# Attention score ring cut from three PSUM banks to two, with the freed bank made a second bank for the miscellaneous PE tasks

A Trainium2 kernel in raw Bass, reviewed for correctness before it was run.

## The reference

~~~python
import numpy as np
import jax
import jax.numpy as jnp
def _softmax(x, axis=-1):
    return jax.nn.softmax(x, axis=axis)
def _gelu(x):
    return jax.nn.gelu(x, approximate=True)
def _silu(x):
    return jax.nn.silu(x)
def _sigmoid(x):
    return jax.nn.sigmoid(x)
def _layernorm(x, axis=-1, eps=1e-05):
    m = jnp.mean(x, axis=axis, keepdims=True)
    v = jnp.var(x, axis=axis, keepdims=True)
    return (x - m) / jnp.sqrt(v + eps)
def _scatter_add(tgt, idx, src, axis=0):
    return tgt.at[idx].add(src)
def _segment_sum(src, seg, n):
    return jax.ops.segment_sum(src, seg, n)
kernel_name = 'mk_audio_tower_d1_tok_audfeat512_r4_606d0a'
def setup_inputs(seed: int=0):
    np.random.seed(seed)
    _w = jnp.asarray
    def _rec_inputs():
        import jax
        import jax.numpy as jnp
        _rk = jax.random.key(seed)
        x = -3.53888e-05 + 1.00021 * jax.random.normal(jax.random.fold_in(_rk, 1), (16, 750, 23), jnp.float32)
        return x
    x = _rec_inputs()
    def _L0_tok_setup():
        import jax, jax.numpy as jnp
        import numpy as np
        CONTEXT = 5
        DILATION = 1
        BN_EPS = 1e-05
        def _tdnn_forward(x, W, b, gamma, beta):
            B, T, D = x.shape
            L = T - (CONTEXT - 1) * DILATION
            frames = jnp.stack([jax.lax.dynamic_slice_in_dim(x, k * DILATION, L, axis=1) for k in range(CONTEXT)], axis=2)
            patches = frames.reshape(B, L, CONTEXT * D)
            y = jnp.einsum('blf,of->blo', patches, W) + b
            y = jax.nn.relu(y)
            mean = jnp.mean(y, axis=(0, 1))
            var = jnp.var(y, axis=(0, 1))
            y = (y - mean) * jax.lax.rsqrt(var + BN_EPS) * gamma + beta
            return y
        key = jax.random.key(seed)
        k1, k2, k3 = jax.random.split(key, 3)
        B, T, D, O = (64, 1024, 23, 128)
        x = jax.random.normal(k1, (B, T, D), dtype=jnp.float32)
        fan_in = D * CONTEXT
        bound = 1.0 / np.sqrt(fan_in)
        W = jax.random.uniform(k2, (O, fan_in), dtype=jnp.float32, minval=-bound, maxval=bound)
        b = jax.random.uniform(k3, (O,), dtype=jnp.float32, minval=-bound, maxval=bound)
        gamma = jnp.ones((O,), dtype=jnp.float32)
        beta = jnp.zeros((O,), dtype=jnp.float32)
        return {'x': x, 'W': W, 'b': b, 'gamma': gamma, 'beta': beta}
    _L0_tok_all = _L0_tok_setup()
    _L0_tok_in = {k: v for k, v in _L0_tok_all.items() if k in ('W', 'b', 'gamma', 'beta')}
    del _L0_tok_all
    def _L0_attn_setup():
        import jax, jax.numpy as jnp
        import numpy as np
        N_HEAD = 8
        def _split_heads(x, n_head):
            b, s, c = x.shape
            return x.reshape(b, s, n_head, c // n_head).transpose(0, 2, 1, 3)
        key = jax.random.key(seed)
        ks = jax.random.split(key, 5)
        D = 128
        q = jax.random.normal(ks[0], (2, 1024, D), dtype=jnp.float32)
        s = 0.02
        Wq = jax.random.normal(ks[1], (D, D), dtype=jnp.float32) * s
        Wk = jax.random.normal(ks[2], (D, D), dtype=jnp.float32) * s
        Wv = jax.random.normal(ks[3], (D, D), dtype=jnp.float32) * s
        Wo = jax.random.normal(ks[4], (D, D), dtype=jnp.float32) * s
        z = jnp.zeros((D,), dtype=jnp.float32)
        return {'q': q, 'Wq': Wq, 'bq': z, 'Wk': Wk, 'bk': z, 'Wv': Wv, 'bv': z, 'Wo': Wo, 'bo': z}
    _L0_attn_all = _L0_attn_setup()
    _L0_attn_in = {k: v for k, v in _L0_attn_all.items() if k in ('Wq', 'bq', 'Wk', 'bk', 'Wv', 'bv', 'Wo', 'bo')}
    del _L0_attn_all
    def _L0_ffn_setup():
        import jax, jax.numpy as jnp
        import numpy as np
        B, S, D = (8, 1024, 128)
        H = 512
        O = 128
        E = 8
        TOP_K = 1
        key = jax.random.key(seed)
        ks = jax.random.split(key, 8)
        sc = 0.02
        return {'x': jax.random.normal(ks[0], (B, S, D), dtype=jnp.float32), 'Wr': jax.random.normal(ks[1], (D, E), dtype=jnp.float32) * sc, 'br': jnp.zeros((E,), dtype=jnp.float32), 'W1': jax.random.normal(ks[2], (E, D, H), dtype=jnp.float32) * sc, 'b1': jnp.zeros((E, H), dtype=jnp.float32), 'W2': jax.random.normal(ks[3], (E, H, O), dtype=jnp.float32) * sc, 'b2': jnp.zeros((E, O), dtype=jnp.float32)}
    _L0_ffn_all = _L0_ffn_setup()
    _L0_ffn_in = {k: v for k, v in _L0_ffn_all.items() if k in ('Wr', 'br', 'W1', 'b1', 'W2', 'b2')}
    del _L0_ffn_all
    return {'x': x, 'L0_tok_W': _L0_tok_in['W'], 'L0_tok_b': _L0_tok_in['b'], 'L0_tok_gamma': _L0_tok_in['gamma'], 'L0_tok_beta': _L0_tok_in['beta'], 'L0_attn_Wq': _L0_attn_in['Wq'], 'L0_attn_bq': _L0_attn_in['bq'], 'L0_attn_Wk': _L0_attn_in['Wk'], 'L0_attn_bk': _L0_attn_in['bk'], 'L0_attn_Wv': _L0_attn_in['Wv'], 'L0_attn_bv': _L0_attn_in['bv'], 'L0_attn_Wo': _L0_attn_in['Wo'], 'L0_attn_bo': _L0_attn_in['bo'], 'L0_ffn_Wr': _L0_ffn_in['Wr'], 'L0_ffn_br': _L0_ffn_in['br'], 'L0_ffn_W1': _L0_ffn_in['W1'], 'L0_ffn_b1': _L0_ffn_in['b1'], 'L0_ffn_W2': _L0_ffn_in['W2'], 'L0_ffn_b2': _L0_ffn_in['b2']}
def reference(x, L0_tok_W, L0_tok_b, L0_tok_gamma, L0_tok_beta, L0_attn_Wq, L0_attn_bq, L0_attn_Wk, L0_attn_bk, L0_attn_Wv, L0_attn_bv, L0_attn_Wo, L0_attn_bo, L0_ffn_Wr, L0_ffn_br, L0_ffn_W1, L0_ffn_b1, L0_ffn_W2, L0_ffn_b2):
    import jax
    import jax.numpy as jnp
    def _L0_tok_ref(x, W, b, gamma, beta):
        import jax, jax.numpy as jnp
        import numpy as np
        CONTEXT = 5
        DILATION = 1
        BN_EPS = 1e-05
        def _tdnn_forward(x, W, b, gamma, beta):
            B, T, D = x.shape
            L = T - (CONTEXT - 1) * DILATION
            frames = jnp.stack([jax.lax.dynamic_slice_in_dim(x, k * DILATION, L, axis=1) for k in range(CONTEXT)], axis=2)
            patches = frames.reshape(B, L, CONTEXT * D)
            y = jnp.einsum('blf,of->blo', patches, W) + b
            y = jax.nn.relu(y)
            mean = jnp.mean(y, axis=(0, 1))
            var = jnp.var(y, axis=(0, 1))
            y = (y - mean) * jax.lax.rsqrt(var + BN_EPS) * gamma + beta
            return y
        return _tdnn_forward(x, W, b, gamma, beta)
    def _L0_attn_ref(q, Wq, bq, Wk, bk, Wv, bv, Wo, bo):
        import jax, jax.numpy as jnp
        import numpy as np
        N_HEAD = 8
        def _split_heads(x, n_head):
            b, s, c = x.shape
            return x.reshape(b, s, n_head, c // n_head).transpose(0, 2, 1, 3)
        qp = _split_heads(q @ Wq.T + bq, N_HEAD)
        kp = _split_heads(q @ Wk.T + bk, N_HEAD)
        vp = _split_heads(q @ Wv.T + bv, N_HEAD)
        dh = qp.shape[-1]
        scale = 1.0 / jnp.sqrt(jnp.asarray(dh, dtype=qp.dtype))
        scores = jnp.einsum('bhqd,bhkd->bhqk', qp, kp) * scale
        probs = jax.nn.softmax(scores, axis=-1)
        attn = jnp.einsum('bhqk,bhkd->bhqd', probs, vp)
        b, h, s, _ = attn.shape
        merged = attn.transpose(0, 2, 1, 3).reshape(b, s, h * dh)
        return merged @ Wo.T + bo
    def _L0_ffn_ref(x, Wr, br, W1, b1, W2, b2):
        import jax, jax.numpy as jnp
        import numpy as np
        B, S, D = (8, 1024, 128)
        H = 512
        O = 128
        E = 8
        TOP_K = 1
        b, s, d = x.shape
        xf = x.reshape(-1, d)
        router_logits = xf @ Wr + br
        topk_logits, topk_idx = jax.lax.top_k(router_logits, TOP_K)
        topk_gates = jax.nn.softmax(topk_logits, axis=1)
        out = jnp.zeros((xf.shape[0], O), dtype=x.dtype)
        for k in range(TOP_K):
            idx_k = topk_idx[:, k]
            gate_k = topk_gates[:, k:k + 1]
            for e in range(E):
                h = jax.nn.relu(xf @ W1[e] + b1[e])
                oe = h @ W2[e] + b2[e]
                mask = (idx_k == e)[:, None]
                out = out + jnp.where(mask, gate_k * oe, 0.0)
        return out.reshape(b, s, O)
    h = _L0_tok_ref(x, L0_tok_W, L0_tok_b, L0_tok_gamma, L0_tok_beta)
    h = h + _L0_attn_ref(_layernorm(h, axis=-1), L0_attn_Wq, L0_attn_bq, L0_attn_Wk, L0_attn_bk, L0_attn_Wv, L0_attn_bv, L0_attn_Wo, L0_attn_bo)
    h = h + _L0_ffn_ref(_layernorm(h, axis=-1), L0_ffn_Wr, L0_ffn_br, L0_ffn_W1, L0_ffn_b1, L0_ffn_W2, L0_ffn_b2)
    return h
_drawn_inputs = setup_inputs
def setup_inputs(seed=0):
    import zlib
    import numpy as np
    out = dict(_drawn_inputs(seed))
    spreads = {'L0_tok_gamma': (1.0, 0.2),
     'L0_tok_beta': (0.0, 0.1),
     'L0_attn_bq': (0.0, 0.8),
     'L0_attn_bk': (0.0, 0.8),
     'L0_attn_bv': (0.0, 0.342),
     'L0_attn_bo': (0.0, 0.1),
     'L0_ffn_br': (0.0, 0.1),
     'L0_ffn_b1': (0.0, 0.285),
     'L0_ffn_b2': (0.0, 0.1)}
    factors = {'L0_attn_Wq': 8.0, 'L0_attn_Wk': 8.0, 'L0_attn_Wv': 6.776}
    for name, (base, spread) in spreads.items():
        noise = np.random.default_rng([zlib.crc32(name.encode()), seed]).standard_normal(out[name].shape)
        drawn = base * np.exp(spread * noise) if base else spread * noise
        out[name] = jnp.asarray(drawn.astype(out[name].dtype))
    for name, factor in factors.items():
        out[name] = (out[name] * factor).astype(out[name].dtype)
    return out
~~~

## The kernel before

This version passed the check below.

Parts that the change does not touch are left out, as marked.

~~~python
import concourse.bass as bass
from concourse import mybir
from contextlib import ExitStack
def audio_tower(
    nc: bass.Bass,
    x_t: bass.AP,
    tok_w: bass.AP,
    tok_b: bass.AP,
    gamma: bass.AP,
    beta: bass.AP,
    wq: bass.AP,
    bq: bass.AP,
    wk: bass.AP,
    bk: bass.AP,
    wv: bass.AP,
    bv: bass.AP,
    wo: bass.AP,
    bo: bass.AP,
    wr: bass.AP,
    br: bass.AP,
    w1: bass.AP,
    b1: bass.AP,
# ... lines 23 to 25 left out
):
# ... lines 27 to 29 left out
    ALU = mybir.AluOpType
    ACT = mybir.ActivationFunctionType
    AX = mybir.AxisListType
    FEAT, B, T = x_t.shape
    TAPS, D = tok_w.shape
    CONTEXT = TAPS // FEAT
    L = T - CONTEXT + 1
    HALF = L // 2
    H = 8
    DH = D // H
    NT = -(-L // D)
    LP = NT * D
    LAST = L - (NT - 1) * D
    GH = 4
    QUAD = 32
    E, _, HID = w1.shape
    JH = HID // D
    EPS = 1e-5
    SCALE = DH ** -0.5
    NTOK = B * L
    CAP = (-(-NTOK // D) + 1) * D
    DEAD = E * CAP
    SLOTS = (NTOK + E * (D - 1)) // D + 1
    ROUND = 6
    assert SLOTS <= 128
    FAR = 1 << 20
    ROW = 2 * D + 4
    ID, GATE = 2 * D, 2 * D + 1
    Q_PARTS = (0, 0, 1, 1, 0, 2)
    K_PARTS = (0, 1, 0, 1, 2, 0)
    KR = len(Q_PARTS) * DH
    KM = KR + 2
    STEPS = H * 2 * NT
    PASS = NT * GH
    GROUPS = STEPS // GH
    LEAD = 60
    PARTS = 1
    WEIGH_AT = (7, 11, 15, 19, 23, 27)
    OUT_AT = 4
    LN1_AT = (22, 23, 24, 26, 27, 28)
    LN2_AT = (42, 43, 44, 46, 47, 48)
    T_AT, INV_AT, MULT_AT, BACK_AT = (54, 57, 5, 8), (60, 11), (62, 13), (16, 19)
    ROUTE_AT = (59, 60, 61, 62, 63, 64)
    RANK_AT = (82, 83, 86, 87, 88)
    SCATTER_AT = (0, 3, 6, 9, 12, 15)
    N_ST, N_MX, N_P = 3, 3, 3
    WIDE = 16
    CHUNKS = ((0, 1), (1, 3), (3, 6), (6, 9), (9, 12), (12, B))
    SPAN = B * T - (CONTEXT - 1)
    q_dram = nc.dram_tensor("q_parts_dram", (D, 3, L), bf16).ap()
    k_dram = nc.dram_tensor("k_parts_dram", (D, 3, L), bf16).ap()
    rows_dram = nc.dram_tensor("routed_rows_dram", (DEAD + D, ROW), fp32).ap()
    out_rows = out.rearrange("b t d -> (b t) d")
    ctx = ExitStack()
    with ctx:
        def sb(name, shape, dt=fp32):
            return ctx.enter_context(nc.sbuf_tensor(name, shape, dt))
        def sem(name):
            return ctx.enter_context(nc.semaphore(name))
        seq = sb("seq", [128, B * LP])
        RING, QW = N_P * GH * HALF, H * LP // 2
        arena = sb("arena", [128, RING + 2 * QW + 2 * LP])
        patches = arena[0:TAPS, 0:SPAN]
        p_ring = arena[:, 0:RING]
        probs = p_ring.rearrange("p (n j t) -> p n j t", n=N_P, j=GH)
        q_rows = [arena[0:KM, RING + QW * n:RING + QW * (n + 1)].bitcast(bf16).rearrange("p (h t) -> p h t", h=H)
                  for n in range(2)]
# ... lines 97 to 166 left out
        W_ALL = B1 + JH
        w_sb = seq[:, 0:E * W_ALL].rearrange("p (e n) -> p e n", e=E)
        W_LAST = -(-E * W_ALL // LP)
# ... lines 170 to 172 left out
        lane = sb("lane", [128, 1])
        tiles_i = sb("tiles_i", [128, E], i32)
        count, tiles_f, tiles, cum, skip_e, zero_e, beyond, beyond_w = (sb(n, [128, E]) for n in (
            "count", "tiles_f", "tiles", "cum", "skip_e", "zero_e", "beyond", "beyond_w"))
        slot_e, slot_r, slot_r0 = sb("slot_e", [128, 1]), sb("slot_r", [128, 1]), sb("slot_r0", [128, 1])
        slot_e_i, slot_r_i = sb("slot_e_i", [1, 128], i32), sb("slot_r_i", [1, 128], i32)
        def of_ring(first, n):
            return p_ring[:, first:first + n]
        slot_rows = [of_ring(ROW * n, ROW) for n in range(ROUND)]
        slot_y = [of_ring(ROUND * ROW + D * n, D) for n in range(ROUND)]
        slot_xt = [of_ring(ROUND * (ROW + D) + D * n, D) for n in range(2)]
        slot_ht = [of_ring(ROUND * (ROW + D) + 2 * D + HID * n, HID) for n in range(2)]
        slot_w = [seq[:, W_ALL * n:W_ALL * (n + 1)] for n in (E, E + 1)] + [values[1][:, :, :, :].rearrange("p t h c -> p (t h c)")[:, 0:W_ALL]]
        slot_id = sb("slot_id", [128, ROUND], i32)
        N_W = len(slot_w)
        FRONT_BANKS, TAIL_BANKS = (0, 1, 2, 3, 4, 5, 6, 7), (7, 0, 1, 2, 3, 4, 5)
        psum = ctx.enter_context(nc.psum_tensor("psum", [128, 8, 512], fp32))
        st_bank = [psum[:, n, :] for n in range(N_ST)]
        mx_bank = [psum[:, N_ST + n, :] for n in range(N_MX)]
        o_bank = psum[:, 6, :]
        misc = psum[:, 7, :]
        misc_b = misc.bitcast(bf16)
        s_tokw = sem("s_tokw")
        s_tokb = sem("s_tokb")
        s_const = sem("s_const")
        s_w = sem("s_w")
        s_frames = [sem(f"s_frames{n}") for n in range(len(CHUNKS))]
        s_rest = [sem(f"s_rest{n}") for n in range(len(CHUNKS))]
        s_tok = sem("s_tok")
        s_tok_y = sem("s_tok_y")
        s_tok_st = sem("s_tok_st")
        s_bn_pow = sem("s_bn_pow")
        s_pool_c = sem("s_pool_c")
        s_vec_c = sem("s_vec_c")
        s_minus = sem("s_minus")
        s_st = sem("s_st")
        s_exp = sem("s_exp")
        s_pv = sem("s_pv")
        s_o = sem("s_o")
        s_mx = sem("s_mx")
        s_red = sem("s_red")
        s_max = sem("s_max")
        s_misc = sem("s_misc")
        s_free = sem("s_free")
        s_ht = sem("s_ht")
        s_ln = sem("s_ln")
# ... lines 219 to 252 left out
        FIRST_LOOP = 1
        FILLS = (("HTOK", 0, 1), ("HTOK", 1, 4), ("PROJ", 0, 30), ("PROJ", 1, 35), ("MAX1", 0, 42), ("XNT", 0, 47),
                 ("XNT", 1, 50), ("Q", 0, 54), ("Q", 1, 58), ("K", 0, 62), ("K", 1, 66), ("V", 0, 69), ("V", 1, 72),
                 ("RANK", 0, 80), ("MAX0", 0, 88))
        STAGE = {"V": 2, "MAX1": 0, "HTOK": 2, "XNT": 2, "PROJ": -1, "Q": 2, "MAX0": 1, "K": 2, "RANK": -1}
        def live(i, ahead):
            return not isinstance(i, int) or 0 <= i + ahead < B
        def fills_before(i):
            def count(n):
                return sum(0 <= n + STAGE[name] < B for name, *_ in FILLS)
            if isinstance(i, int):
                return sum(count(n) for n in range(-2, i))
            return (i - FIRST_LOOP) * len(FILLS) + sum(count(n) for n in range(-2, FIRST_LOOP))
        def fill(i, task, part):
            k = 0
            for name, p, _ in FILLS:
                if (name, p) == (task, part):
                    return fills_before(i) + (k + 1)
                k += live(i, STAGE[name])
        def bank(i, task, part):
            n = fill(i, task, part) - fills_before(i) - 1
            if is_body(i, FIRST_BODY):
                return psum[:, n % len(FRONT_BANKS), :]
            if is_body(i, LAST_BODY):
                return psum[:, TAIL_BANKS[n % len(TAIL_BANKS)], :]
            return misc
        def bank_free(engine, i, task, part):
            ahead = {FIRST_BODY: len(FRONT_BANKS), LAST_BODY: len(TAIL_BANKS)}.get(i, 1)
            wait(engine, s_free, max(fill(i, task, part) - ahead, fills_before(i)))
        def in_turn(engine, i, task, part):
            if is_body(i, FIRST_BODY) or is_body(i, LAST_BODY):
                wait(engine, s_free, fill(i, task, part) - 1)
        def scores(i, s):
            return i * STEPS + (s + 1)
        def maximum_of(i, s):
            return (i, s + LEAD) if s + LEAD < STEPS else (i + 1, s + LEAD - STEPS)
        def run_bodies(engine, body):
            for i in range(-2, FIRST_LOOP):
                body(i, i % 2)
            for i in range(FIRST_LOOP, B + 1):
                body(i, i % 2)
        def run_slots(engine, ahead, turn):
            for s in range(ROUND):
                turn(s, s, 0)
            rounds = (SLOTS - ahead) // ROUND
            with engine.Fori(1, rounds) as v:
                for u in range(ROUND):
                    turn(v * ROUND + u, u, v)
            for s in range(rounds * ROUND, SLOTS):
                turn(s, s % ROUND, s // ROUND)
        ROUTES, RANKS, MERGED = 6, 4, 4
        TABLES = 11
        TURNS = 10
# ... lines 306 to 313 left out
        FIRST_BODY, LAST_BODY = -2, B
        def is_body(i, number):
            return isinstance(i, int) and i == number
        def norm_rows(ops, dst, src, mean_var, r_root, counter):
            for t in range(NT):
                last = ops.tensor_scalar(dst(t), src(t), mean_var[:, t, 0:1], r_root[:, t:t + 1],
                                         ALU.subtract, ALU.mult)
            last.then_inc(counter, 1)
        def split(engine, ops, counts, i, name):
            full, rest, part, k = {"Q": (q_full, q_rest, q_part, 0), "K": (k_full, k_rest, k_part, 3)}[name]
            done = (i + 2) * 6 + k
            engine.wait_ge(s_free, fill(i, name, 1))
            ops.tensor_tensor(rest[:, :], full[:, :], part[:, 0, :], ALU.subtract).then_inc(s_split, 1)
            wait_apart(engine, s_split, done + 1, counts)
            ops.tensor_scalar(part[:, 1, :], rest[:, :], 1.0, None, ALU.mult).then_inc(s_split, 1)
            engine.wait_ge(s_split, done + 2)
            ops.tensor_tensor(part[:, 2, :], rest[:, :], part[:, 1, :], ALU.subtract).then_inc(s_split, 1)
        def pad_regions(engine, experts):
            engine.wait_ge(s_tab, 1)
            for e in experts:
                first = engine.value_load(pad_i[0:1, e:e + 1], min_val=0, max_val=DEAD - D)
                engine.dma_start(rows_dram[bass.ds(first, D), :], pad_row[:, :]).then_inc(s_pad, 16)
        def wait(engine, semaphore, value):
            if not isinstance(value, int) or value > 0:
                engine.wait_ge(semaphore, value)
        def wait_apart(engine, semaphore, value, counts):
            engine.wait_ge(semaphore, value)
            engine.sem_inc(counts, 1)
        def kn(kt):
            return LAST if kt == NT - 1 else D
        def step_of(s):
            p, kt, j = s // PASS, s % PASS // GH, s % GH
            return p // 2, p % 2, kt, GH * (p // 2) + j, j
        def load_patches(engine, c, low, high):
            t0, t1 = CHUNKS[c][0] * T, min(CHUNKS[c][1] * T, SPAN)
            taps = bass.AP(x_t.tensor, x_t.offset + low * B * T + t0, [[B * T, high - low], [1, CONTEXT], [1, t1 - t0]])
            engine.dma_start(patches[CONTEXT * low:CONTEXT * high, t0:t1], taps)\
                  .then_inc((s_frames if low == 0 else s_rest)[c], 16)
        def load_tok_w(engine, low, high):
            engine.dma_start(tok_w_sb[CONTEXT * low:CONTEXT * high, :],
                             tok_w.rearrange("(k f) d -> f k d", f=FEAT)[low:high, :, :]).then_inc(s_tokw, 16)
# ... lines 355 to 357 left out
        def _(sp):
# ... lines 359 to 367 left out
            for j in range(GH):
                sp.dma_start(wo_wr[QUAD * j:QUAD * (j + 1), 0:D],
                             wo.rearrange("(g j c) d -> j g c d", g=2, j=GH)[j, :, :, :]).then_inc(s_const, 16)
                sp.dma_start(bv_sb[QUAD * j:QUAD * (j + 1), :],
                             bv.rearrange("(g j c) -> j g c", g=2, j=GH)[j, :, :].unsqueeze(2)).then_inc(s_const, 16)
            sp.wait_ge(s_pool_c, 2)
            sp.dma_start(rows_dram[DEAD:DEAD + D, :], pad_row[:, :]).then_inc(s_pad, 16)
# ... lines 375 to 381 left out
            def store_q(i, parts):
                for part in parts:
                    if part == 0:
                        sp.wait_ge(s_free, fill(i, "Q", 1))
                    else:
                        sp.wait_ge(s_split, (i + 2) * 6 + part + 1)
                    sp.dma_start(q_dram[:, part, :], q_part[:, part, :]).then_inc(s_q_w, 16)
            def store_k(i, part):
                if part == 0:
                    sp.wait_ge(s_free, fill(i, "K", 1))
                else:
                    sp.wait_ge(s_split, (i + 2) * 6 + part + 4)
# ... lines 394 to 403 left out
            def body(i, par):
                if live(i, 1):
                    wait(sp, s_st, i * STEPS if live(i, -1) else 0)
                    load_parts(1 - par, 1, "Q", (0, 1, 2))
                    load_parts(1 - par, 1, "K", (0, 1, 2))
                if live(i, 0):
                    sp.wait_ge(s_free, fill(i, "MAX1", 0))
                    for n in range(2):
                        sp.dma_start(q_rows[par][KR + n:KR + n + 1, GH:H, 0:L],
                                     max_rows[1][GH * n:GH * (n + 1), :]).then_inc(s_mrow, 16)
                if isinstance(i, int) and i == W_LAST + 2:
                    sp.wait_ge(s_ln2, W_LAST + 1)
# ... lines 416 to 421 left out
                if live(i, 2):
                    wait(sp, s_ld[1], (i + 2) * 192)
                    store_q(i, range(3 if is_body(i, FIRST_BODY) else 1))
                    store_k(i, 0)
                if live(i, 1):
                    sp.wait_ge(s_free, fill(i, "MAX0", 0))
                    for n in range(2):
                        sp.dma_start(q_rows[1 - par][KR + n:KR + n + 1, 0:GH, 0:L],
                                     max_rows[0][GH * n:GH * (n + 1), :]).then_inc(s_mrow, 16)
                if live(i, 2):
                    if not is_body(i, FIRST_BODY):
# ... lines 433 to 449 left out
            for n in range(ROUND):
                sp.wait_ge(s_out[n], 16 * len(range(n, SLOTS, ROUND)))
        @block.gpsimd
        def _(pool):
# ... lines 454 to 510 left out
            def body(i, par):
                if live(i, -2):
                    scatter(i, i - 2)
                if live(i, 2):
# ... lines 515 to 526 left out
                    if is_body(i, FIRST_BODY):
                        pool.wait_ge(s_cv, 2)
                    pool.wait_ge(s_free, fill(i, "HTOK", 1))
                    nc.gpsimd.tensor_tensor(h_wr[:, b % 4, :, :], h_wr[:, b % 4, :, :],
                                            row_c[:, :].unsqueeze(1).to_broadcast([128, NT, E]), ALU.add)
# ... lines 532 to 534 left out
                if live(i, -1):
                    r = i - 1
                    wait(pool, s_scat, r * (NT * 16))
                    nc.gpsimd.iota(rows[:, :, ID].bitcast(i32), [[D, NT]], base=r * L, channel_multiplier=1)\
                      .then_inc(s_ids, 1)
# ... lines 540 to 582 left out
        def _(act):
# ... lines 584 to 586 left out
            for n in range(2 * B):
                b, half = n // 2, n % 2
                act.wait_ge(s_tok, n + 1)
                nc.scalar.activation(seq[:, b * LP + half * HALF:b * LP + (half + 1) * HALF],
                                     psum[:, n % 8, 0:HALF], ACT.Relu, bias=tok_b_sb[:, 0:1]).then_inc(s_tok_y, 1)
            act.wait_ge(s_tok_st, 2 * B + 5)
            act.wait_ge(s_vec_c, 1)
            def normed(b, k):
                last = nc.scalar.activation(h_t[:, HALF * k:HALF * (k + 1)], seq[:, bass.ds(b * LP + HALF * k, HALF)],
                                            ACT.Identity, bias=bn_shift[:, 0:1], scale=bn_scale[:, 0:1])
                if k == 1:
                    last.then_inc(s_ht, 1)
            normed(0, 0)
            normed(0, 1)
            def copy_out(i, name, part, dst):
                act.wait_ge(s_misc, fill(i, name, part))
                in_turn(act, i, name, part)
                if name == "HTOK":
                    nc.scalar.copy(h_wr[:, (i + 2) % 4, 3 * part:3 * (part + 1), :].rearrange("p t e -> p (t e)"),
                                   bank(i, name, part)[:, 3 * D:3 * D + 3 * E])
                nc.scalar.copy(dst, bank(i, name, part)[:, 0:3 * D]).then_inc(s_free, 1)
            def max_out(i, b, g, name):
                act.wait_ge(s_misc, fill(i, name, 0))
                wait(act, s_mrow, (b - 1) * 64 + 32 * (g + 1) if not isinstance(b, int) or b > 0 else 0)
                nc.scalar.copy(max_rows[g][:, :], misc_b[0:2 * GH, 0:L]).then_inc(s_free, 1)
            def q_or_k(i, name, half, k):
                full, part, bias, scale = {"Q": (q_full, q_part, bq4, SCALE), "K": (k_full, k_part, bk_sb, 1.0)}[name]
                dst = (full[:, :] if k == 0 else part[:, 0, :])[:, HALF * half:HALF * (half + 1)]
                if k == 0:
                    act.wait_ge(s_misc, fill(i, name, half))
                    in_turn(act, i, name, half)
                    if name == "Q":
                        wait(act, s_q_w, (i + 2) * 48)
                    else:
                        for n in range(3):
                            wait(act, s_k_w[n], (i + 2) * 16)
                last = nc.scalar.activation(dst, bank(i, name, half)[:, 0:HALF], ACT.Identity, bias=bias[:, 0:1], scale=scale)
                if k == 1:
                    last.then_inc(s_free, 1)
            def values_out(i, k):
                act.wait_ge(s_misc, fill(i, "V", k))
                in_turn(act, i, "V", k)
                nc.scalar.copy(values[(i + 2) % 3][:, 3 * k:3 * (k + 1), :, 0:DH],
                               bank(i, "V", k)[:, 0:3 * D].rearrange("p (t h d) -> p t h d", t=3, h=H)).then_inc(s_free, 1)
            def constants():
                act.wait_ge(s_cp, 2)
                nc.scalar.copy(wo_t, st_bank[0][:, 0:D]).then_inc(s_ca, 1)
                act.wait_ge(s_cp, 3)
                nc.scalar.copy(wo_wr[:, D:D + E], st_bank[2][:, 0:E])
                nc.scalar.copy(bo_t, mx_bank[0][:, 0:D]).then_inc(s_ca, 1)
            def body(i, par):
                if is_body(i, FIRST_BODY + 1):
                    constants()
                for s in range(STEPS):
                    if live(i, 0):
                        g, qh, kt, h, j = step_of(s)
                        G = s // GH
                        if j == 0:
                            wait(act, s_pv, i * GROUPS + (G - N_P + 1))
                        act.wait_ge(s_st, scores(i, s))
                        nc.scalar.activation(probs[0:kn(kt), G % N_P, j, :], st_bank[s % N_ST][0:kn(kt), 0:HALF],
                                             ACT.Exp).then_inc(s_exp, 1)
                    if s % PASS == OUT_AT:
                        b, p = (i, s // PASS - 1) if s >= PASS else (i - 1, 3)
                        if live(i, 0 if s >= PASS else -1):
                            act.wait_ge(s_pv, b * GROUPS + NT * (p + 1))
                            if p % 2 == 0:
                                wait(act, s_turn, (b - 1) * TURNS + 2 * p + 2 if b > 0 else 0)
                            nc.scalar.copy(o_un[:, p // 2, p % 2 * HALF:(p % 2 + 1) * HALF], o_bank[:, 0:HALF])\
                              .then_inc(s_o, 1)
                    if s == 42 and live(i, 0):
                        max_out(i, i, 1, "MAX1")
                    if s in (1, 4) and live(i, 2):
                        part = s // 4
                        wait(act, s_ln_p, ln_p_done(i + 2))
                        copy_out(i, "HTOK", part, h_cur[:, 3 * part:3 * (part + 1), :].rearrange("p t d -> p (t d)"))
                    if s in (47, 50) and live(i, 2):
# ... lines 664 to 680 left out
            def relu(s, n):
# ... lines 682 to 685 left out
                for k in range(JH):
                    last = nc.scalar.activation(slot_ht[n % 2][:, D * k:D * (k + 1)],
                                                psum[:, 2 + n % 2, D * k:D * (k + 1)], ACT.Relu,
                                                bias=slot_w[n % N_W][:, B1 + k:B1 + k + 1])
                last.then_inc(s_fr, 1)
            def xt_evac(s, n):
                act.wait_ge(s_fx, s + 1)
                if not isinstance(s, int) or s >= 2:
                    act.wait_ge(s_f1, s - 1)
                nc.scalar.copy(slot_xt[n % 2][:, :], psum[:, n % 2, 0:D]).then_inc(s_fxt, 1)
            def act_turn(s, n, r):
                if not isinstance(s, int) or s + 1 < SLOTS:
# ... lines 698 to 702 left out
        def _(dve):
# ... lines 704 to 731 left out
            dve.wait_ge(s_cp, 1)
            nc.vector.tensor_tensor(wr_c[:, :], wr_sb[:, :], psum[:, 0, 0:E], ALU.subtract).then_inc(s_cw, 1)
            nc.vector.tensor_copy(bv_all, bv_sb[:, 0:1].to_broadcast([128, D])).then_inc(s_cw, 1)
            dve.wait_ge(s_bn_pow, 1)
# ... lines 736 to 745 left out
            def layer_moments(st, mean_var, out_var, counter, done):
                wait_apart(dve, counter, done + 1, s_apart_v)
                for t in range(NT):
                    last = nc.vector.bn_aggr(mean_var[:, t, :], st[:, t, :])
                last.then_inc(counter, 1)
                dve.wait_ge(counter, done + 2)
                nc.vector.tensor_scalar(out_var[:, :], mean_var[:, :, 1], EPS, None, ALU.add).then_inc(counter, 1)
            def maxima(b, g, n):
                k = 3 * g
                full = neg_max[:, 24 * g:24 * (g + 1)].rearrange("p (h t) -> p t h", h=GH)
                if n == 0:
                    dve.wait_ge(s_red, b * STEPS + STEPS // 2 * (g + 1))
                    nc.vector.tensor_reduce(neg_max[:, 24 * g:24 * (g + 1)],
                                            half_max[:, 48 * g:48 * (g + 1)].rearrange("p (n a) -> p n a", a=2),
                                            AX.X, ALU.max, negate=True).then_inc(s_max, 1)
                elif n == 1:
                    dve.wait_ge(s_max, b * 6 + (k + 1))
# ... lines 763 to 786 left out
            def constants():
                dve.wait_ge(s_cp, 2)
                nc.vector.tensor_tensor(bo_all[:, :], bo_bc[:, :], st_bank[1][:, 0:D], ALU.add).then_inc(s_cv, 1)
                dve.wait_ge(s_cp, 4)
                nc.vector.tensor_copy(row_c[:, :], mx_bank[1][:, 0:E]).then_inc(s_cv, 1)
            def residual(i, r, k):
                dve.wait_ge(s_misc, fill(i, "PROJ", k))
                in_turn(dve, i, "PROJ", k)
                if k == 0:
                    dve.wait_ge(s_ln_p, ln_p_done(r + 1))
                    wait(dve, s_scat, r * (NT * 16))
                both = bank(i, "PROJ", k)[:, 0:3 * (D + E)].rearrange("p (t d) -> p t d", t=3)
                nc.vector.tensor_tensor(raw[:, 3 * k:3 * (k + 1), :], both[:, :, D:D + E],
                                        h_wr[:, r % 4, 3 * k:3 * (k + 1), :], ALU.add)
                nc.vector.tensor_tensor(
                    rows[:, 3 * k:3 * (k + 1), 0:D], both[:, :, 0:D],
                    seq[:, bass.ds(r * LP + 3 * D * k, 3 * D)].rearrange("p (t d) -> p t d", t=3), ALU.add)\
                    .then_inc(s_free, 1)
            def per(a):
                return a[:, :].unsqueeze(2).to_broadcast([128, NT, E])
# ... lines 807 to 829 left out
            def ranks(i, r, k):
                if k == 0:
                    dve.wait_ge(s_misc, fill(i, "RANK", 0))
                    in_turn(dve, i, "RANK", 0)
                    nc.vector.tensor_tensor(place[:, :, :],
# ... lines 835 to 837 left out
                elif k == 1:
                    dve.wait_ge(s_rk, r * RANKS + 1)
                    nc.vector.tensor_tensor(next_row[:, :], bank(i, "RANK", 0)[:, NT * E:(NT + 1) * E], next_row[:, :],
                                            ALU.add)\
                      .then_inc(s_free, 1)
                elif k == 2:
                    nc.vector.tensor_tensor(place1[:, :, :], place[:, :, :], onehot[:, 0:NT, :], ALU.mult)\
# ... lines 845 to 851 left out
            def body(i, par):
                if is_body(i, FIRST_BODY + 1):
                    constants()
                for s in range(STEPS):
# ... lines 856 to 873 left out
                    if s in LN1_AT and live(i, 2):
                        if s == LN1_AT[0]:
                            dve.wait_ge(s_free, fill(i, "HTOK", 1))
                            wait(dve, s_ln_p, ln_p_done(i + 2))
                        layer_stats(LN1_AT.index(s), h_cur, stats, s_ln)
                        if s == LN1_AT[-1] and is_body(i, FIRST_BODY):
# ... lines 880 to 885 left out
                    if s in LN2_AT and live(i, -1):
                        if s == LN2_AT[0]:
                            dve.wait_ge(s_free, fill(i, "PROJ", 1))
                            wait(dve, s_ln2_p, ln2_p_done(i - 1))
                        layer_stats(LN2_AT.index(s), rows, stats2, s_ln2)
                        if s == LN2_AT[-1] and is_body(i, LAST_BODY):
# ... lines 892 to 956 left out
        def _(pe):
            pe.wait_ge(s_tokw, 16 * 2)
            for n in range(2 * B):
# ... lines 960 to 966 left out
                nc.tensor.matmul(psum[:, n % 8, 0:HALF], tok_w_sb[:, :],
                                 patches[:, b * T + half * HALF:b * T + (half + 1) * HALF],
                                 start=True, stop=True).then_inc(s_tok, 1)
            pe.wait_ge(s_tok_y, 2 * B)
            pe.wait_ge(s_pool_c, 2)
            pe.wait_ge(s_vec_c, 1)
            pe.wait_ge(s_const, 16 * 18)
            pe.wait_ge(s_cw, 1)
            nc.tensor.matmul(psum[:, 0, 0:E], mean_w[:, :], wr_sb[:, :], start=True, stop=True).then_inc(s_cp, 1)
            pe.wait_ge(s_cw, 3)
            def quad(dst, weights, moving, start=True, stop=True):
                for n in range(0, dst.shape[0], QUAD):
                    m = min(QUAD, dst.shape[0] - n)
                    last = nc.tensor.matmul(dst[n:n + m], weights[:, n:n + m], moving, start=start, stop=stop)
                return last
            def transposes(to, part, src):
                for n in range(3):
                    last = nc.tensor.transpose(to[:, D * n:D * (n + 1)], src(3 * part + n), ident[:, :])
                return last
            def task(i, par, name, part):
                bank_free(pe, i, name, part)
                to = bank(i, name, part)
                if name == "V":
                    for n in range(3):
                        t = 3 * part + n
                        last = quad(to[:, D * n:D * (n + 1)], xn_t[:, D * t:D * (t + 1)], wv_sb[:, :])
                elif name in ("MAX0", "MAX1"):
                    g = int(name[3])
                    pe.wait_ge(s_max, (i + (1 - g)) * 6 + 3 * (g + 1))
                    for t in range(NT):
                        last = nc.tensor.transpose(misc_b[0:2 * GH, D * t:D * (t + 1)],
                                                   max_parts[:, g, t, :, :].rearrange("p a h -> p (a h)"), identb[:, :])
                elif name == "HTOK":
                    pe.wait_ge(s_ht, (i + 2) + 1)
                    last = transposes(to, part, lambda t: h_t[:, D * t:D * (t + 1)])
                    for n in range(3):
                        t = 3 * part + n
                        last = quad(to[:, 3 * D + E * n:3 * D + E * (n + 1)], h_t[:, D * t:D * (t + 1)], wr_c[:, :])
                elif name == "XNT":
                    pe.wait_ge(s_ln_p, ln_p_done(i + 3) - 1)
                    last = transposes(to, part, lambda t: xn[:, t, :])
                elif name == "PROJ":
                    pe.wait_ge(s_turn, (i - 1) * TURNS + 9 + part)
                    for n in range(3):
                        t = 3 * part + n
                        last = quad(to[:, (D + E) * n:(D + E) * (n + 1)], merged_t[:, D * t:D * (t + 1)], wo_wr[:, :])
                elif name in ("Q", "K"):
                    if name == "Q" and part == 0:
                        pe.wait_ge(s_free, fill(i, "XNT", 1))
                    for first, n in ((0, HALF // 2), (HALF // 2, HALF - HALF // 2)):
                        last = quad(to[:, first:first + n], (wq_sb if name == "Q" else wk_sb)[:, :],
                                    xn_t[:, part * HALF + first:part * HALF + first + n])
                else:
# ... lines 1020 to 1024 left out
                    last = quad(to[:, 0:(NT + 1) * E], ones_b[:, :], zero_b[:, :], start=False)
                last.then_inc(s_misc, 1)
            def weigh(b, G, k):
                p, kt = G // NT, G % NT
                first = HALF * k // PARTS
                n = HALF * (k + 1) // PARTS - first
                if k == 0:
                    pe.wait_ge(s_exp, scores(b, GH * (G + 1) - 1))
                    if kt == 0:
                        wait(pe, s_o, b * 4 + p)
                for j in range(GH):
                    last = nc.tensor.matmul(o_bank[32 * j:32 * (j + 1), first:first + n],
                                            values[b % 3][0:kn(kt), kt, GH * (p // 2) + j, :],
                                            probs[0:kn(kt), G % N_P, j, first:first + n],
                                            start=kt == 0 and k == 0, stop=kt == NT - 1, skip_group_check=True)
                if k == PARTS - 1:
                    last.then_inc(s_pv, 1)
            def constants():
                nc.tensor.transpose(st_bank[0][:, 0:D], wo_wr[:, 0:D], ident[:, :])
                nc.tensor.matmul(st_bank[1][:, 0:D], bv_all, wo_wr[:, 0:D], start=True, stop=True).then_inc(s_cp, 1)
                pe.wait_ge(s_ca, 1)
                pe.wait_ge(s_cv, 1)
                nc.tensor.matmul(st_bank[2][:, 0:E], wo_t, wr_c[:, :], start=True, stop=True)
                nc.tensor.transpose(mx_bank[0][:, 0:D], bo_all[:, :], ident[:, :]).then_inc(s_cp, 1)
                pe.wait_ge(s_ca, 2)
                nc.tensor.matmul(mx_bank[1][:, 0:E], bo_t, wr_c[:, :], start=True, stop=True).then_inc(s_cp, 1)
            def body(i, par):
                if is_body(i, FIRST_BODY + 1):
                    pe.wait_ge(s_free, fills_before(i))
                    constants()
                if is_body(i, LAST_BODY):
                    pe.wait_ge(s_exp, B * STEPS)
                    pe.wait_ge(s_red, B * STEPS)
                for s in range(STEPS):
                    b, m = maximum_of(i, s)
                    if 0 <= b < B:
                        h, t, half = m // 12, m % 12 // 2, m % 2
                        if m % 48 == 0:
                            pe.wait_ge(s_ld[m // 48], b * 192 + 192)
                        wait(pe, s_red, b * STEPS + (m + 1 - N_MX))
                        quad(mx_bank[m % N_MX][:, 0:HALF], q_rows[b % 2][0:KR, h, D * t:D * (t + 1)],
                             k_rows[b % 2][0:KR, h, half * HALF:(half + 1) * HALF]).then_inc(s_mx, 1)
                    if live(i, 0):
                        g, qh, kt, h, j = step_of(s)
                        if s % 48 == 0:
                            pe.wait_ge(s_mrow, i * 64 + 32 * (g + 1))
                        wait(pe, s_exp, scores(i, s) - N_ST)
                        quad(st_bank[s % N_ST][0:kn(kt), 0:HALF], k_rows[par][0:KM, h, D * kt:D * kt + kn(kt)],
                             q_rows[par][0:KM, h, qh * HALF:(qh + 1) * HALF]).then_inc(s_st, 1)
# ... lines 1074 to 1082 left out
            nc.tensor.transpose(misc[0:1, 0:D], slot_e[:, :], ident[:, :])
            nc.tensor.transpose(misc[0:1, D:2 * D], slot_r[:, :], ident[:, :]).then_inc(s_tab_t, 1)
            def x_t_slot(s, n, r):
                pe.wait_ge(s_in[n], r * 16 + 16)
                if not isinstance(s, int) or s >= 2:
                    pe.wait_ge(s_fxt, s - 1)
                nc.tensor.transpose(psum[:, n % 2, 0:D], slot_rows[n][:, D:2 * D], ident[:, :]).then_inc(s_fx, 1)
            def layer1(s, n):
                pe.wait_ge(s_fw, s + 1)
# ... lines 1092 to 1094 left out
                for k in range(JH):
                    last = nc.tensor.matmul(psum[:, 2 + n % 2, D * k:D * (k + 1)],
                                            slot_w[n % N_W][:, W1 + D * k:W1 + D * (k + 1)], slot_xt[n % 2][:, :],
                                            start=True, stop=True)
                last.then_inc(s_f1, 1)
            def layer2(s, n):
                pe.wait_ge(s_fr, s + 1)
                if not isinstance(s, int) or s >= 3:
                    pe.wait_ge(s_fb, s - 2)
                for k in range(JH):
                    last = nc.tensor.matmul(psum[:, 5 + n % 3, 0:D], slot_ht[n % 2][:, D * k:D * (k + 1)],
                                            slot_w[n % N_W][:, W2 + D * k:W2 + D * (k + 1)],
                                            start=k == 0, stop=k == JH - 1)
                last.then_inc(s_f2, 1)
            def pe_turn(s, n, r):
                if not isinstance(s, int) or s + 1 < SLOTS:
# ... lines 1111 to 1118 left out
def kernel(**inputs):
# ... lines 1120 to 1136 left out
    args = [nc.dram_tensor(n, v.shape, mybir.dt.from_np(v.dtype), kind="ExternalInput").ap()
# ... lines 1138 to 1140 left out
    args.append(nc.dram_tensor("out_dram", shape, mybir.dt.float32, kind="ExternalOutput").ap())
# ... lines 1142 to 1144 left out
~~~

## The change

The change takes one PSUM bank from the ring of score tiles and gives it to the side tasks (HTOK, PROJ, MAX, XNT, Q, K, V, RANK), which until now shared bank 7. The side tasks alternate between banks 7 and 5, so PE can fill one while ACT or DVE empties the other. Evacuations stay in fill order through `in_turn`, so `s_free` remains a plain count. The one-time constants that used the third score bank move to `mx_bank[2]`.

~~~diff
--- before.py
+++ after.py
@@ -71,9 +71,9 @@
     T_AT, INV_AT, MULT_AT, BACK_AT = (54, 57, 5, 8), (60, 11), (62, 13), (16, 19)
     ROUTE_AT = (59, 60, 61, 62, 63, 64)
     RANK_AT = (82, 83, 86, 87, 88)
     SCATTER_AT = (0, 3, 6, 9, 12, 15)
-    N_ST, N_MX, N_P = 3, 3, 3
+    N_ST, N_MX, N_P = 2, 3, 3
     WIDE = 16
     CHUNKS = ((0, 1), (1, 3), (3, 6), (6, 9), (9, 12), (12, B))
     SPAN = B * T - (CONTEXT - 1)
     q_dram = nc.dram_tensor("q_parts_dram", (D, 3, L), bf16).ap()
@@ -190,9 +190,9 @@
         st_bank = [psum[:, n, :] for n in range(N_ST)]
         mx_bank = [psum[:, N_ST + n, :] for n in range(N_MX)]
         o_bank = psum[:, 6, :]
         misc = psum[:, 7, :]
-        misc_b = misc.bitcast(bf16)
+        misc_banks = [psum[:, 7, :], psum[:, 5, :]]
         s_tokw = sem("s_tokw")
         s_tokb = sem("s_tokb")
         s_const = sem("s_const")
         s_w = sem("s_w")
@@ -274,15 +274,15 @@
             if is_body(i, FIRST_BODY):
                 return psum[:, n % len(FRONT_BANKS), :]
             if is_body(i, LAST_BODY):
                 return psum[:, TAIL_BANKS[n % len(TAIL_BANKS)], :]
-            return misc
+            return misc_banks[n % 2]
         def bank_free(engine, i, task, part):
-            ahead = {FIRST_BODY: len(FRONT_BANKS), LAST_BODY: len(TAIL_BANKS)}.get(i, 1)
+            n = fill(i, task, part) - fills_before(i)
+            ahead = {FIRST_BODY: len(FRONT_BANKS), LAST_BODY: len(TAIL_BANKS)}.get(i, min(n, 2))
             wait(engine, s_free, max(fill(i, task, part) - ahead, fills_before(i)))
         def in_turn(engine, i, task, part):
-            if is_body(i, FIRST_BODY) or is_body(i, LAST_BODY):
-                wait(engine, s_free, fill(i, task, part) - 1)
+            wait(engine, s_free, fill(i, task, part) - 1)
         def scores(i, s):
             return i * STEPS + (s + 1)
         def maximum_of(i, s):
             return (i, s + LEAD) if s + LEAD < STEPS else (i + 1, s + LEAD - STEPS)
@@ -606,10 +606,11 @@
                                    bank(i, name, part)[:, 3 * D:3 * D + 3 * E])
                 nc.scalar.copy(dst, bank(i, name, part)[:, 0:3 * D]).then_inc(s_free, 1)
             def max_out(i, b, g, name):
                 act.wait_ge(s_misc, fill(i, name, 0))
+                in_turn(act, i, name, 0)
                 wait(act, s_mrow, (b - 1) * 64 + 32 * (g + 1) if not isinstance(b, int) or b > 0 else 0)
-                nc.scalar.copy(max_rows[g][:, :], misc_b[0:2 * GH, 0:L]).then_inc(s_free, 1)
+                nc.scalar.copy(max_rows[g][:, :], bank(i, name, 0).bitcast(bf16)[0:2 * GH, 0:L]).then_inc(s_free, 1)
             def q_or_k(i, name, half, k):
                 full, part, bias, scale = {"Q": (q_full, q_part, bq4, SCALE), "K": (k_full, k_part, bk_sb, 1.0)}[name]
                 dst = (full[:, :] if k == 0 else part[:, 0, :])[:, HALF * half:HALF * (half + 1)]
                 if k == 0:
@@ -631,9 +632,9 @@
             def constants():
                 act.wait_ge(s_cp, 2)
                 nc.scalar.copy(wo_t, st_bank[0][:, 0:D]).then_inc(s_ca, 1)
                 act.wait_ge(s_cp, 3)
-                nc.scalar.copy(wo_wr[:, D:D + E], st_bank[2][:, 0:E])
+                nc.scalar.copy(wo_wr[:, D:D + E], mx_bank[2][:, 0:E])
                 nc.scalar.copy(bo_t, mx_bank[0][:, 0:D]).then_inc(s_ca, 1)
             def body(i, par):
                 if is_body(i, FIRST_BODY + 1):
                     constants()
@@ -993,9 +994,9 @@
                 elif name in ("MAX0", "MAX1"):
                     g = int(name[3])
                     pe.wait_ge(s_max, (i + (1 - g)) * 6 + 3 * (g + 1))
                     for t in range(NT):
-                        last = nc.tensor.transpose(misc_b[0:2 * GH, D * t:D * (t + 1)],
+                        last = nc.tensor.transpose(to.bitcast(bf16)[0:2 * GH, D * t:D * (t + 1)],
                                                    max_parts[:, g, t, :, :].rearrange("p a h -> p (a h)"), identb[:, :])
                 elif name == "HTOK":
                     pe.wait_ge(s_ht, (i + 2) + 1)
                     last = transposes(to, part, lambda t: h_t[:, D * t:D * (t + 1)])
@@ -1043,9 +1044,9 @@
                 nc.tensor.transpose(st_bank[0][:, 0:D], wo_wr[:, 0:D], ident[:, :])
                 nc.tensor.matmul(st_bank[1][:, 0:D], bv_all, wo_wr[:, 0:D], start=True, stop=True).then_inc(s_cp, 1)
                 pe.wait_ge(s_ca, 1)
                 pe.wait_ge(s_cv, 1)
-                nc.tensor.matmul(st_bank[2][:, 0:E], wo_t, wr_c[:, :], start=True, stop=True)
+                nc.tensor.matmul(mx_bank[2][:, 0:E], wo_t, wr_c[:, :], start=True, stop=True)
                 nc.tensor.transpose(mx_bank[0][:, 0:D], bo_all[:, :], ident[:, :]).then_inc(s_cp, 1)
                 pe.wait_ge(s_ca, 2)
                 nc.tensor.matmul(mx_bank[1][:, 0:E], bo_t, wr_c[:, :], start=True, stop=True).then_inc(s_cp, 1)
             def body(i, par):
~~~

## The check

The check is the build for the chip, then a run in the instruction-level simulator with its race detector on. The run must end, and the outputs must be finite and agree with the reference within bounds. The ways it can end:

A. it passes
B. a data race: two accesses to the same memory (SBUF, PSUM or DRAM) that nothing orders, a PSUM bank conflict among them
C. a semaphore race: a wait that different increments can meet, or an increment or clear that is not ordered with a wait and can change what the wait sees
D. deadlock or hang: instructions wait on each other for ever, whether the build finds the cycle, the simulator stops, or the run times out
E. NaN or inf turns up in an output or on the way
F. wrong values: finite, but they differ from the reference by more than the check allows
G. a read of memory that was never written or still holds another tile's data, or an access out of bounds
H. the build refuses the kernel: no space, an operand or instruction that the hardware rules do not allow, or a check of the builder such as low-precision accumulation
I. the chip stops the program with an error

## The review, before the run

**Bank map.** With `N_ST = 2`, scores use banks 0 and 1. `mx_bank` becomes 2, 3, 4, `o_bank` stays 6, and `misc_banks` are 7 and 5. No two roles overlap in bodies -1 to 15.

**Reuse of the two banks.** `bank` takes `misc_banks[n % 2]`, with `n` restarting in each body. A full body has 15 fills, so the last fill (MAX0, index 14) and the next body's first fill both use bank 7. This is the obvious place for an overwrite.
- First fill: `min(n, 2)` is 1, so PE waits for `fill - 1`, which means everything is freed.
- Second fill, bank 5: it waits for `fill - 2 = fills_before(i)`, so the previous body's RANK (index 13, bank 5) is freed.
- From the third on, `fill - 2` is exactly the previous user of the same bank.
- Shorter bodies follow the same rule: body -1 has 11 fills and body 15 has 4 (PROJ, PROJ, MAX1, RANK).

**Order of `s_free`.** ACT and DVE both increment it, and PE no longer forces one fill at a time, so each evacuation needs its own turn. `copy_out`, `q_or_k` at `k == 0`, `values_out`, `residual`, `ranks` at `k == 0` and now `max_out` all call `in_turn`, which is now unconditional. RANK increments only at `k == 1`, but MAX0 waits for that count. Every increment is chained to the one before. The SP and split waits on `fill(...)` therefore still name one evacuation.

**Dependencies once implied by the single bank.**
- Q waits explicitly for `fill(i, "XNT", 1)`.
- XNT waits on `s_ln_p`, PROJ on `s_turn`, MAX on `s_max`, HTOK on `s_ht`.
- RANK's waits are not shown. It already ran in the last body with seven banks, so it did not depend on serial fills there.
- ACT's overwrite of a `h_wr` slot follows DVE's last residual through the `s_free` chain.

**Score ring.** `wait(pe, s_exp, scores(i, s) - N_ST)` and both `s % N_ST` indices follow the constant. 96 steps is even, so parity holds across bodies.

**Deadlock.** If ACT stops after exp `a`, PE still reaches score `a + 2`. The visible ACT waits need PE steps no later than their own: HTOK 1/4 against 1/4, MAX1 42 against 42, XNT 47/50 against 47/50. Weigh of group G runs near step 4G+7 and needs exp 4G+3. Exp 4G needs group G-3, weighed near 4G-5. The added `in_turn` waits were formerly implied by `s_misc`, so they add no new cycle.

**Constants.** They still occupy banks 0 to 4, after PE waits for all first-body fills. The new use of `mx_bank[2]` (bank 4) matters because maxima overwrite it at step 38 of body -1 with no `s_red` wait. ACT reads it before the `bo_t` copy, whose increment takes `s_ca` to 2, and PE waits for 2. `copy_out` already relies on the same in-order ACT completion. `mx_bank[1]` is read by DVE exactly as before, with the same semaphores.

**Last body and tail.** `bank_free` there waits at least for `fills_before(B)`, so bank 5 is free. PE also drains `s_exp` and `s_red`. The tail's `psum[:, 5 + n % 3]` comes later.

**Shapes.** The MAX transposes write 768 bf16 of the 1024 in a bank, and writer and reader bitcast the same `bank(...)`. HTOK and PROJ need 408 fp32 columns of 512. The PSUM page of the Trainium skill gives collisions per bank and quadrant, so a PE write to bank 5 beside a read of bank 7 is legal. Each fill that opens with a start flag clears only its own bank. Arithmetic is unchanged.

**Least trust.** The `mx_bank[2]` handoff, and omitted lines that might still name `misc_b`, `st_bank[2]` or a fixed bank. Every visible use has been converted.

Chances: A 87%, B 5%, C 2%, D 2%, E 0.5%, F 1%, G 1%, H 1%, I 0.5%.

Forecast: A.

## The result

The version failed with a data race.

~~~text
PsumBankConflict: PSUM bank conflict (core 0): PE WRITE(psum) and the earlier DVE READ(psum) both use PSUM bank 3, partitions 0-31, and nothing orders them: the earlier instruction is DVE instruction #84 and engine PE is only synchronized with DVE instructions through #83. Two engines may not access one 2048-byte PSUM bank within the same 32-partition quadrant at the same time, reads included and whether or not their bytes overlap (here partitions 0-127 on DVE and 0-31 on PE): the bank is one single-ported RAM per partition and the hardware does not arbitrate. On trn2 the NEFF runs to completion and NRT reports TRAINIUM_NC_ERROR_TYPE_PSUM_COLLISION (NRT_EXEC_COMPLETED_WITH_ERR, code 1004), a colliding read can return corrupted data and a colliding Activation or DVE write is mostly dropped; measured for every pairing of a PE write, an Activation read or write and a DVE read or write in one block, clean across quadrants and across banks. Order the two with a semaphore wait, or put them on different banks. (neuron-cc's scheduler fences such pairs, in a pass concourse does not run; Tile serializes the accesses to each PSUM bank.)
Prior Instruction I-7945 : DVE TensorCopy wait:S[s_cp]>=4 out=[dt.float32@row_c_set:[[8, 128], [1, 8]]] in=[dt.float32@psum_set+1536:[[4096, 128], [1, 8]]]  update:S[s_cv]++1
Current Instruction I-13102 :  PE Matmult out=[dt.float32@psum_set+1536:[[4096, 32], [1, 373]]] in=[dt.bfloat16@k_rows0_set+373:[[5968, 96], [1, 373]], dt.bfloat16@arena_set+8952:[[24312, 96], [1, 32]]] start_tensor_calc=True stop_tensor_calc=True tile_size=(128, 32) tile_position=(0, 0) 
~~~

## The repair

A later version passed the same check. Against the failing version:

~~~diff
--- before.py
+++ after.py
@@ -1056,18 +1056,20 @@
                 if is_body(i, LAST_BODY):
                     pe.wait_ge(s_exp, B * STEPS)
                     pe.wait_ge(s_red, B * STEPS)
                 for s in range(STEPS):
                     b, m = maximum_of(i, s)
                     if 0 <= b < B:
                         h, t, half = m // 12, m % 12 // 2, m % 2
                         if m % 48 == 0:
                             pe.wait_ge(s_ld[m // 48], b * 192 + 192)
+                        if is_body(i, FIRST_BODY + 1) and m == 1:
+                            pe.wait_ge(s_cv, 2)
                         wait(pe, s_red, b * STEPS + (m + 1 - N_MX))
                         quad(mx_bank[m % N_MX][:, 0:HALF], q_rows[b % 2][0:KR, h, D * t:D * (t + 1)],
                              k_rows[b % 2][0:KR, h, half * HALF:(half + 1) * HALF]).then_inc(s_mx, 1)
                     if live(i, 0):
                         g, qh, kt, h, j = step_of(s)
                         if s % 48 == 0:
                             pe.wait_ge(s_mrow, i * 64 + 32 * (g + 1))
                         wait(pe, s_exp, scores(i, s) - N_ST)
                         quad(st_bank[s % N_ST][0:kn(kt), 0:HALF], k_rows[par][0:KM, h, D * kt:D * kt + kn(kt)],
~~~

## Why

**The pair.** The tool names DVE's copy of `mx_bank[1]` into `row_c` (I-7945) as the reader. That is `nc.vector.tensor_copy(row_c[:, :], mx_bank[1][:, 0:E])` in DVE's `constants()`, which waits for `s_cp` 4 and lifts `s_cv` to 2. With `N_ST = 2`, `mx_bank[1]` is bank 3, and the printed offset 1536 is 3 × 512.

The writer is a maxima matmul. `HALF` is 373 and `RING` is 3 × 4 × 373 = 4476 fp32, or 8952 bf16. The operands `arena_set+8952` and `k_rows0_set+373` are therefore head 0, t = 0, half = 1, so m = 1 of an even b. `m % N_MX` = 1 gives bank 3 again.

With b = 0 this runs in body -1 at step 37, because 37 + 60 - 96 = 1. The ring wait there is `0 + (1 + 1 - 3)` = -1, so `wait` emits nothing. The wait on `s_ld[0]` at m = 0 concerns loads. In the printed lines PE waits only for `s_cv` 1, which matches "synchronized with DVE instructions through #83".

**Why the earlier version passed.** The same two instructions met there in bank 4, also with no direct wait, so some indirect path ordered them. The change altered one visible PE wait between `constants()` and step 37, the `bank_free` of HTOK part 1.
- Body -2 has 10 fills, so `fills_before(-1)` = 10. In body -1 HTOK 0 is fill 11, HTOK 1 is fill 12 and XNT 0 is fill 13.
- Before, HTOK 1 waited for `s_free` ≥ 12 - 1 = 11, which is ACT's evacuation of HTOK 0.
- After, `min(n, 2)` is 2 and it waits for 10. PE already waited for that at the start of the body.
- The next fill, XNT 0, waits for 11, but `FILLS` places it at step 47, after step 37.

ACT's evacuation of HTOK 0 is preceded by `wait(act, s_ln_p, ln_p_done(i + 2))`. Pool waits for `s_cv` 2 in its first body. If Pool's last increment of `s_ln_p` for that item follows this wait, the old chain was DVE read, `s_cv` 2, Pool, `s_ln_p`, ACT, `s_free` 11, PE. The Pool lines that would show the increment are left out, so this link is inferred. That PE lost the wait for fill 11 is counted from printed code.

The bank move itself did not create the pair. Relaxing `bank_free` removed an order that the constants had borrowed.

**The repair.** Its only addition is a wait for `s_cv` 2 before m = 1 of body -1:

`if is_body(i, FIRST_BODY + 1) and m == 1:`
`pe.wait_ge(s_cv, 2)`

`s_cv` reaches 2 on the DVE read itself, so PE cannot write bank 3 until that read has completed. This is a cure: the order is now stated directly. It adds no cycle: PE's earlier wait for `s_cv` 1 means DVE is already inside `constants()`, and its copy then waits for `s_cp` 4, which PE issued earlier in program order. m = 0 goes to bank 2, whose last reader is ACT's `bo_t` copy. PE already waits for that through `s_ca` 2.

The `if` confines the wait to that one step, and the two-bank scheme stays. The same check passed afterwards, so no other conflict that it detects remained.

The evidence does not settle whether the two accesses overlapped in simulated time. The tool reports missing order, not a wrong value.

## On a chip

It can do harm: the PSUM page of the Trainium skill says a PE write meeting a VectorE read in one bank and quadrant is not arbitrated, raises `PSUM_COLLISION` (status 1004) and mostly gives the reader wrong data. By the code, a matmul that ran first would also overwrite the eight columns from which `row_c` is taken, and `row_c` is added to `h_wr`, which `residual` adds into the router's `raw`. Whether the timing on a chip brings the two together is not shown.

## The review in hindsight

The step that failed is "`mx_bank[1]` is read by DVE exactly as before, with the same semaphores." The reader's own lines were indeed unchanged. It was assumed, without checking, that PE's next write to that bank was still ordered behind the read.

Three sentences earlier the review had the right test. It noted that the maxima overwrite `mx_bank[2]` in body -1 "with no `s_red` wait" and looked for another order. The same question one step earlier, for m = 1 and `mx_bank[1]`, finds `pe.wait_ge(s_cv, 1)` in PE's `constants()` and no printed PE wait for 2.

The paragraph "Dependencies once implied by the single bank" went through the side tasks only. It left out other PE work that leaned on those fills. The review checked that the new second-fill wait of `fills_before(i)` was enough to reuse bank 5. It did not ask what else the old wait had ordered: in body -1 it drops from 11 to 10. The left-out Pool lines hide part of the old chain, but the missing direct wait was visible.

## What to carry to other kernels

When a buffer wait is relaxed, for example from one outstanding fill to two, list everything the old wait ordered, including work on other banks that never named that semaphore. For each one-time use of a ring bank during setup, find the ring's first write to that bank and the wait that orders it after each of the setup's accesses. The first `N` trips of a ring usually skip their wait, so any order behind another engine's earlier use of those banks must come from some other wait or a barrier.
